# A change to a kernel

A Trainium2 kernel in raw Bass. Each change is traced through the code before it is run; then its result is given, and at the end why.

## The inputs

From the reference program:

~~~python
kernel_name = 'mk_macaron_d2_jaxref_r8_35ed95'
~~~

The reference program's inputs, by name, type and shape:

~~~text
L0_attn_x: float32 [8, 256, 256]
L0_attn_w_qkv: float32 [256, 768]
L0_attn_w_proj: float32 [256, 256]
L0_ffn_w1: float32 [1024, 256]
L0_ffn_b1: float32 [1024]
L0_ffn_w2: float32 [256, 1024]
L0_ffn_b2: float32 [256]
L1_attn_w_qkv: float32 [256, 768]
L1_attn_w_g: float32 [256, 256]
L1_attn_w_proj: float32 [256, 256]
L1_attn_gn_weight: float32 [256]
L1_attn_gn_bias: float32 [256]
L1_ffn_gate_w: float32 [626, 256]
L1_ffn_gate_b: float32 [626]
L1_ffn_vector_pool: float32 [625, 33, 256]
~~~

## The kernel

This version passes the check below. Parts that the changes do not touch are left out, as marked.

~~~python
from contextlib import ExitStack
import concourse.bass as bass
import numpy as np
from concourse import mybir
P = 128
NB, T, D = 8, 256, 256
H, HD = 16, 16
F = 1024
NV, NL, LAYER = 625, 33, 16
KT = D // P
TT = T // P
FT = F // P
# ... lines 13 to 26 left out
AX = mybir.AxisListType
RMAX = bass.bass_isa.ReduceOp.max
RADD = bass.bass_isa.ReduceOp.add
XN_SCALE = 1024.0
# ... lines 31 to 35 left out
NORM_OF = {("ffn", 0): 0, ("project", 0): 1, ("ffn", 1): 2, ("gate", 0): 3, ("project", 1): 4, ("gate", 1): 5}
UPDATE_OF = {("ffn", 0): 0, ("output", 0): 1, ("ffn", 1): 2, ("gate", 0): 3, ("output", 1): 4, ("gate", 1): 5}
def constants():
# ... lines 39 to 49 left out
    scale = grow[None, :].astype(np.float64) ** (t[:, None] / f(512.0)).astype(np.float64)
# ... lines 51 to 62 left out
        e, part, d = row // 64, (row % 64) // HD, row % HD
# ... lines 64 to 75 left out
def macaron_kernel(nc, a, out, schedule=SCHEDULE):
    ctx = ExitStack()
    with ctx:
# ... lines 79 to 82 left out
        def part(arena, start, shape, dt=F32):
            n = int(np.prod(shape)) * (2 if dt in (F16, BF16) else 4) // 4
            v = arena[:, start // 4:start // 4 + n]
            if dt != F32:
                v = v.bitcast(dt)
            names = "abcde"[:len(shape)]
            return v.rearrange(f"p ({' '.join(names)}) -> p {' '.join(names)}",
                               **{c: s for c, s in zip(names, shape)})
        x = sb("x", [P, NB * TT, D])
        turned_x = sb("turned_x", [P, 2 * TT * D + 2 * KT * T])
        xn = part(turned_x, 0, [2, TT, D])
# ... lines 94 to 99 left out
        ident = sb("ident", [P, P])
# ... lines 101 to 108 left out
        table = sb("table", [P, 2 * 2 * KT * T])
# ... lines 110 to 118 left out
        vout = part(vouts, 0, [NB * TT, D])
# ... lines 120 to 138 left out
        xh = part(late, 8192, [2, KT, T], F16)
# ... lines 140 to 149 left out
        mx = part(table, 4096, [2, TT, H])
        mrest = part(table, 4352, [TT, H])
# ... lines 152 to 160 stand in the diff
        found = sb("found", [P, 2, TT, 8], U32)
        safe = sb("safe", [P, 2, TT, 1], U32)
# ... lines 163 to 167 left out
        def sc(i):
            return small[:, i:i + 1]
        H_SCALE, Y_SCALE, S_SCALE = 0, 1, (2, 3)
        ps = ctx.enter_context(nc.psum_tensor("ps", [P, 8, 512], F32))
        def bank(i, *shape):
            v = ps[:, i, :]
            if not shape:
                return v
            names = "abcd"[:len(shape)]
            return v.rearrange(f"p ({' '.join(names)}) -> p {' '.join(names)}",
                               **{c: s for c, s in zip(names, shape)})
        tr_bank = bank(0, KT, T)
# ... lines 180 to 186 left out
        x_ready, norm_step, var_ready, rstd_ready, xn_ready, turned, xT_ready = (
            sem(n) for n in ("x_ready", "norm_step", "var_ready", "rstd_ready", "xn_ready", "turned", "xT_ready"))
# ... lines 189 to 196 left out
        vaug_ready, pv_done, o_kept, o_turned, recip_done, normed = (
            sem(n) for n in ("vaug_ready", "pv_done", "o_kept", "o_turned", "recip_done", "normed"))
        rs_done, masked, copied, centre_step, centred, squared, rooted, scaled, gate_step, gated = (
            sem(n) for n in ("rs_done", "masked", "copied", "centre_step", "centred", "squared",
                             "rooted", "scaled", "gate_step", "gated"))
        out_copied, out_turned, oT_ready, out_done = (sem(n) for n in ("out_copied", "out_turned", "oT_ready", "out_done"))
        sc_done, sc_kept, top_step, index_ready, keep_ready, keep_step, keep_added = (
            sem(n) for n in ("sc_done", "sc_kept", "top_step", "index_ready", "keep_ready", "keep_step", "keep_added"))
# ... lines 205 to 207 left out
        def wait(eng, s, value):
            if not (isinstance(value, int) and value <= 0):
                eng.wait_ge(s, value + (1 if s in from_one else 0))
        def wait_apart(eng, s, value):
            wait(eng, s, value)
            eng.nop(nofuse=True)
        def pipeline(eng, step):
            step(0, 0, 0)
            with eng.Fori(0, NB // 2 - 1) as i:
                step(i * 2 + 1, 1, i)
                step(i * 2 + 2, 0, i + 1)
            step(NB - 1, 1, NB // 2 - 1)
            step(NB, 0, NB // 2)
# ... lines 221 to 227 left out
        def following(b):
            return not isinstance(b, int) or b + 1 < NB
        def present(b):
            return not isinstance(b, int) or b < NB
        def preceding(b):
            return not isinstance(b, int) or b >= 1
        def tiles(b):
            return bass.ds(b * TT, TT)
        def tile(b, j):
# ... lines 237 to 242 stand in the diff
            for s in from_one:
                sp.sem_inc(s, 1)
            x_d = a["L0_attn_x"].rearrange("b (j p) d -> p (b j) d", p=P)
            sp.dma_start(ident[:], a["c_ident"]).then_inc(in_ident, 16)
# ... lines 247 to 256 left out
            def attention_weights(r):
                if r == 1:
                    wait(sp, x_ready, 2 * NB)
# ... lines 260 to 276 left out
            if ("gate", 1) in schedule:
                wait(sp, gated, NB)
# ... lines 279 to 281 left out
            with sp.Fori(0, NB) as b:
                wait(sp, x_ready, b + (last * NB + 1))
                sp.dma_start(out_d[:, tiles(b), :], x[:, tiles(b), :]).then_inc(stored, 16)
            sp.wait_ge(stored, 16 * NB)
        @block.tensor
        def _(pe):
            def turn(n, p):
                wait(pe, xn_ready, n + 1)
                wait(pe, xT_ready, n)
                for k in range(KT):
# ... lines 292 to 297 stand in the diff
                    n = b + r * NB
                    wait(pe, xT_ready, b + (l * NB + 1))
                    wait(pe, xl_ready, n + 1)
                    if r == 0 and isinstance(b, int) and b == 0:
# ... lines 302 to 310 left out
                def down(b, p):
# ... lines 312 to 314 left out
                    wait(pe, x_ready, b + u * NB)
                    for q in range(2):
                        wait(pe, hl_done, n * 2 + (q + 1))
                        for j in range(TT):
                            for ft in range(FT // 2 * q, FT // 2 * (q + 1)):
                                for hx in (hh, hl):
# ... lines 321 to 330 stand in the diff
                        down(b - 1, 1 - p)
                pipeline(pe, step)
            def project(r):
                l = NORM_OF["project", r]
# ... lines 335 to 339 left out
                def heads(b, p):
                    n = b + r * NB
                    wait(pe, xT_ready, b + (l * NB + 1))
# ... lines 343 to 356 left out
                def stacks(b, p):
                    n = b + r * NB
                    wait(pe, rl_ready, n + 1)
                    for s in range(8):
# ... lines 361 to 364 left out
                        for i in range(2):
                            for lo, src in enumerate((rh, rl)):
# ... lines 367 to 373 stand in the diff
                    if following(b):
                        turn(b + (l * NB + 1), 1 - p)
                    if preceding(b):
                        stacks(b - 1, 1 - p)
                    if present(b):
                        if r == 0:
                            tokens(wqkv, 2 * D, b, p)
                        else:
                            tokens(wqkv, 2 * D, b * 2 + NB, p)
                            tokens(wg, 0, b * 2 + (NB + 1), p)
                pipeline(pe, step)
# ... lines 385 to 387 left out
            def turn_heads(b, p, r, tile_of=range(TT)):
                n = b + r * NB
                wait(pe, o_kept, n * QUADS + QUADS)
                for j in tile_of:
                    if r == 0:
                        if j == 0:
                            wait(pe, mT_ready, b + 2 if following(b) else NB)
                        wait(pe, normed, b * 2 + j)
                    else:
                        wait(pe, centred, b * 2 + j)
                    for q in range(QUADS):
                        m = nc.tensor.transpose(bank(7)[:, q * P:(q + 1) * P], oT[:, p, q, j * P:(j + 1) * P], ident[:])
                    m.then_inc(o_turned, 1)
# ... lines 401 to 494 left out
            def retain():
# ... lines 496 to 506 left out
                def weigh(b, p, q):
                    wait(pe, masked, b * 8 + (2 * q + 2))
                    wait(pe, copied, b * 4 + (q + 1))
                    values(b, p, q, 1)
                stacks_done(1)
# ... lines 512 to 527 stand in the diff
                def turn_out(b, p):
                    n = b + r * NB
                    wait(pe, out_copied, n + 1)
                    wait(pe, oT_ready, n)
                    for k in range(KT):
                        for j in range(TT):
                            m = nc.tensor.transpose(tr_bank[:, k, j * P:(j + 1) * P], xn[:, p, j, k * P:(k + 1) * P], ident[:])
                    m.then_inc(out_turned, 1)
                turn_out(0, 0)
                def step(b, p, h):
                    if following(b):
# ... lines 539 to 544 stand in the diff
                                m = nc.tensor.matmul(bank(1 + p, TT, D)[:, j, :], xT[:, p, k, j * P:(j + 1) * P],
                                                     wproj[:, k, :], start=(k == 0), stop=(k == KT - 1))
                        m.then_inc(out_done, 1)
                pipeline(pe, step)
            def gate(r):
                l = NORM_OF["gate", r]
# ... lines 551 to 557 stand in the diff
                        wait(pe, xT_ready, b + (l * NB + 1))
                        for j in range(TT):
                            wait(pe, sc_kept, n * 2 + (j - 1))
                            for half in range(2):
                                dst = bank(1 + 2 * j + half)[:, 0:NSH]
# ... lines 563 to 566 left out
                                m = nc.tensor.matmul(dst, three[:], gateb[:, cols], start=False, stop=True)
# ... lines 568 to 575 stand in the diff
                elif name == "project":
                    project(r)
                elif name == "attend":
                    attend()
                elif name == "retain":
# ... lines 581 to 583 left out
                else:
                    gate(r)
        @block.scalar
        def _(act):
            copy = nc.scalar.activation
# ... lines 589 to 599 stand in the diff
                    wait(act, hl_done, n * 2 - 2)
                    for q in range(FT // 2):
                        wait(act, h_done, n * 4 + (q + 1))
                        for f2 in range(2):
                            ft = 2 * q + f2
# ... lines 605 to 616 stand in the diff
                if r == 0:
                    act.wait_ge(zeroed, 2)
                def high(b, p):
# ... lines 620 to 622 left out
                    nc.scalar.activation(rh[:, p], turn1, ACT.Copy).then_inc(rh_ready, 1)
                def stacks(b):
                    n = b + r * NB
                    for s in range(8):
                        which, pair = s // 4, 2 * (s % 4)
                        wait(act, picked, n * 8 + (s + 1))
                        if which == 0:
                            m = nc.scalar.activation(qstack[:, bass.ds(b, 1), pair:pair + 2, :], bank(6 + s % 2, 2, T), ACT.Copy)
                        else:
                            m = nc.scalar.activation(kstack[0:64, bass.ds(b, 1), pair:pair + 2, 0, :],
                                                     bank(6 + s % 2, 2, T)[0:64], ACT.Copy)
                        m.then_inc(stacked_act, 1)
# ... lines 635 to 641 stand in the diff
                    if preceding(b):
                        stacks(b - 1)
                    if present(b):
                        high(b, p)
                        if r == 0:
                            keep(vout, ACT.Copy, b, b)
                        else:
                            keep(vout, ACT.Copy, b, b * 2 + NB)
                            keep(silug, ACT.Silu, b, b * 2 + (NB + 1))
                pipeline(act, step)
            def keep_heads(b, p, q, r):
                n = b + r * NB
                wait(act, pv_done, n * QUADS + (q + 1))
                if q == 0:
                    wait(act, o_turned, n * 2 - 2)
                if r == 0:
                    m = nc.scalar.activation(oT[:, p, q, :], bank(6)[:, 0:T], ACT.Copy)
                else:
                    m = nc.scalar.activation(oT[:, p, q, :], bank(6)[:, 0:T], ACT.Copy, scale=sc(S_SCALE[1]))
                m.then_inc(o_kept, 1)
            def attend():
                def keep_max(b, p):
                    wait(act, m_turned, b + 1)
                    nc.scalar.activation(mT[0:3 * H, p, :], bank(7)[0:3 * H, :].bitcast(BF16)[:, 0:T], ACT.Copy).then_inc(mT_ready, 1)
                def exps(b, q, tile_of=range(TT)):
                    for j in tile_of:
                        wait(act, st_done, b * 8 + (2 * q + j + 1))
                        wait(act, pv_done, b * QUADS + (q - 1))
                        nc.scalar.activation(probs[:, q % 2, j], ps[:, 2 + 2 * j:4 + 2 * j, :].rearrange("p a (b n) -> p (a b) n", b=2),
                                             ACT.Exp, scale=sc(S_SCALE[0])).then_inc(exp_done, 1)
# ... lines 672 to 688 left out
                pipeline(act, step)
            def retain():
                def past(b, q):
# ... lines 692 to 721 stand in the diff
                    wait(act, out_turned, b + (r * NB + 1))
                    nc.scalar.activation(xT[:, p], tr_bank, ACT.Copy).then_inc(oT_ready, 1)
                keep_out(0, 0)
# ... lines 725 to 730 stand in the diff
                def keeping(b, p):
                    wait(act, keep_ready, b + (r * NB + 1))
                    for j in range(TT):
                        xj = x[:, tile(b, j), :]
# ... lines 735 to 741 stand in the diff
                        for j in range(TT):
                            wait(act, sc_done, n * 2 + (j + 1))
                            wait(act, top_step, n * 7 + (2 * j - 4))
                            nc.scalar.activation(scores[:, j, :].rearrange("p (a n) -> p a n", a=2),
                                                 ps[:, 1 + 2 * j:3 + 2 * j, 0:NSH], ACT.Copy).then_inc(sc_kept, 1)
                            if j == 0 and following(b):
                                keep_turned(b + (l * NB + 1), 1 - p)
                            if j == 0 and preceding(b):
# ... lines 750 to 755 stand in the diff
            for raw, over, s, i in ((w1raw, over1, in_w1, 8), (w2raw, over2, in_w2, 9)):
# ... lines 757 to 762 stand in the diff
                elif name == "project":
                    project(r)
                elif name == "attend":
# ... lines 766 to 773 left out
        def _(dve):
# ... lines 775 to 819 left out
            def attention_setup(r):
# ... lines 821 to 833 left out
                V.tensor_scalar(t, t, sc(27), None, ALU.mult).then_inc(att_scaled, 1)
            def moments(l, b, p, free=None):
# ... lines 836 to 841 left out
                else:
                    wait(dve, x_ready, b + ((l - 1) * NB + 1))
# ... lines 844 to 851 left out
                V.tensor_scalar(ve[:, p, :], mv[:, p, :, 1], LN_EPS, None, ALU.add).then_inc(var_ready, 1)
            def normalise(l, b, p):
                n = b + l * NB
                wait(dve, rstd_ready, n + 1)
                wait(dve, turned, n - 1)
                for j in range(TT):
                    m = V.tensor_scalar(xn[:, p, j, :], x[:, tile(b, j), :], mv[:, p, j, 0:1], rstd[:, p, j:j + 1],
                                        ALU.subtract, ALU.mult)
                m.then_inc(xn_ready, 1)
# ... lines 861 to 866 stand in the diff
                    wait(dve, xT_ready, b + (l * NB + 1))
                    V.scalar_tensor_tensor(out=xl[:, p], in0=tr_bank, scalar=XN_SCALE, in1=xh[:, p],
                                           op0=ALU.mult, op1=ALU.subtract).then_inc(xl_ready, 1)
                def gelu_low(b, p):
                    n = b + r * NB
                    wait(dve, y_done, n - 1)
                    for q in range(2):
                        wait(dve, hh_done, n * 2 + (q + 1))
                        fs = slice(FT // 2 * q, FT // 2 * (q + 1))
                        V.scalar_tensor_tensor(out=hl[:, p, fs, :], in0=hf[:, p, fs, :], scalar=sc(H_SCALE), in1=hh[:, p, fs, :],
                                               op0=ALU.mult, op1=ALU.subtract).then_inc(hl_done, 1)
                def add(b):
# ... lines 879 to 881 left out
                    for j in range(TT):
                        xj = x[:, tile(b, j), :]
# ... lines 884 to 890 stand in the diff
                def step(b, p, h):
                    if following(b):
                        norm(l, b + 1, 1 - p)
                        low(b + 1, 1 - p)
                    if r == 0 and isinstance(b, int) and b == 0:
# ... lines 896 to 908 stand in the diff
                    wait(dve, rl_ready, n)
                    for i, (dst, table) in enumerate(((turn1, 0), (turn2, 1)) * 2):
                        which = i // 2
                        wait(dve, projected, n * 4 + (i + 1))
                        V.tensor_tensor(dst[:, which], bank(1 + i, KT, T), tables[:, table, which], ALU.mult).then_inc(multiplied, 1)
# ... lines 914 to 917 left out
                def stacks(b):
                    n = b + r * NB
                    for s in range(4, 8):
# ... lines 921 to 927 stand in the diff
                    if present(b):
                        multiply(b)
                    if preceding(b):
                        stacks(b - 1)
                    if present(b):
                        low(b, p)
                pipeline(dve, step)
            def attend():
                def maxima(b, p, lo, hi):
                    for s in range(lo, hi):
                        j, pair = s // PAIRS, s % PAIRS
                        wait(dve, s_done, b * 16 + (s + 1))
                        V.tensor_reduce(mx[:, p, j, 2 * pair:2 * pair + 2], bank(s % 2, 2, T), AX.X, ALU.max).then_inc(max_done, 1)
# ... lines 941 to 949 left out
                def divide(b, tile_of):
                    for j in tile_of:
                        wait(dve, o_turned, b * 2 + (j + 1))
                        heads = bank(7, H, 32)
                        V.reciprocal(recip.unsqueeze(2), heads[:, :, HD:HD + 1]).then_inc(recip_done, 1)
                        wait(dve, recip_done, b * 2 + (j + 1))
                        V.tensor_tensor(vout[:, tile(b, j), :].rearrange("p a (h d) -> p (a h) d", h=H), heads[:, :, 0:HD],
                                        recip.unsqueeze(2).to_broadcast([P, H, HD]), ALU.mult).then_inc(normed, 1)
                maxima(0, 0, 0, 16)
                max_parts(0, 0)
                def step(b, p, h):
                    if following(b):
                        maxima(b + 1, 1 - p, 0, 8)
                    if preceding(b):
                        divide(b - 1, (0,))
                    if following(b):
                        maxima(b + 1, 1 - p, 8, 14)
                    if preceding(b):
                        divide(b - 1, (1,))
                    if following(b):
                        maxima(b + 1, 1 - p, 14, 16)
                        max_parts(b + 1, 1 - p)
                pipeline(dve, step)
            def retain():
                def mask(b, q):
                    for i, j in ((0, 0), (2, 1)):
                        wait(dve, rs_done, b * 12 + (3 * q + i + 1))
                        if j == 0:
# ... lines 978 to 1000 stand in the diff
                    V.tensor_tensor(gfix, gve, ginv, ALU.mult).then_inc(centre_step, 1)
                    wait(dve, centre_step, b * 12 + 9)
                    V.tensor_tensor(gfix, gfix, ginv, ALU.mult).then_inc(centre_step, 1)
                    wait(dve, centre_step, b * 12 + 10)
                    V.tensor_scalar(gfix, gfix, -0.5, 1.5, ALU.mult, ALU.add).then_inc(centre_step, 1)
# ... lines 1006 to 1012 stand in the diff
                    if present(b):
# ... lines 1014 to 1032 stand in the diff
                        V.tensor_tensor(xb, bank(1 + p, TT, D), xb, ALU.add).then_inc(x_ready, 1)
                pipeline(dve, step)
            def gate(r):
                l, u = NORM_OF["gate", r], UPDATE_OF["gate", r]
                def best(b, p, j):
# ... lines 1038 to 1041 left out
                    wait_apart(dve, x_ready, b + (u * NB - 1))
# ... lines 1043 to 1048 left out
                def choose(b, p):
# ... lines 1050 to 1052 left out
                    V.tensor_scalar(keep[:, p, 0, :], found[:, p, :, 0], float(NV), 0.5, ALU.is_equal, ALU.mult).then_inc(top_step, 1)
                    wait(dve, top_step, n * 7 + 6)
                    V.tensor_scalar(keep[:, p, 1, :], keep[:, p, 0, :], -1.0, 0.5, ALU.mult, ALU.add)
                    V.tensor_tensor(kept_by[:], saved[:, 1, :], keep[:, p, 0, :], ALU.mult).then_inc(top_step, 1)
                    wait(dve, top_step, n * 7 + 7)
                    V.tensor_scalar(kept_scale[:, p, :], kept_by[:], 1.0, None, ALU.add)
                    V.scalar_tensor_tensor(out=kept_shift[:, p, :], in0=saved[:, 0, :], scalar=-1.0, in1=kept_by[:],
                                           op0=ALU.mult, op1=ALU.mult).then_inc(keep_ready, 1)
                def add(b, p, h):
# ... lines 1062 to 1064 left out
                    for j in range(TT):
                        xj = x[:, tile(b, j), :]
# ... lines 1067 to 1073 stand in the diff
                    if present(b):
                        save(b, p)
                        if more:
                            moments(l, b + 2, p, (b + r * NB) * 7 + 1)
                        best(b, p, 0)
                        if more:
# ... lines 1080 to 1096 stand in the diff
                elif name == "retain":
                    retain()
                elif name == "output":
                    output(r)
                else:
                    gate(r)
        @block.gpsimd
        def _(pool):
            G = nc.gpsimd
# ... lines 1106 to 1111 stand in the diff
                    n = b + r * NB
                    wait(pool, y_done, n - 1)
                    for q in range(2):
                        wait_apart(pool, gelu_done, n * 4 + (2 * q + 2))
                        fs = slice(FT // 2 * q, FT // 2 * (q + 1))
                        G.tensor_scalar(hh[:, p, fs, :], hf[:, p, fs, :], sc(H_SCALE), 1.0, ALU.mult, ALU.mult).then_inc(hh_done, 1)
                def bias(b):
                    n = b + r * NB
# ... lines 1120 to 1126 stand in the diff
                    if following(b):
                        root(b + (l * NB + 1), 1 - p)
                    if r == 0 and isinstance(b, int) and b == 0:
                        late_setup()
# ... lines 1131 to 1136 stand in the diff
                G.partition_all_reduce(sc(16), sc(10), P, RMAX).then_inc(spread, 1)
                for i in range(2):
                    pool.wait_ge(abs_summed, i + 1)
                    G.partition_all_reduce(sc(20 + i), sc(8 + i), P, RADD).then_inc(spread, 1)
            def late_setup():
                G.memset(vaug[:].rearrange("p a b c d -> p (a b c d)"), 1.0).then_inc(zeroed, 1)
# ... lines 1143 to 1146 left out
                G.memset(kst[:], 0.0).then_inc(zeroed, 1)
            def spread_max(r):
                pool.wait_ge(maxed, 2 + r)
# ... lines 1150 to 1156 stand in the diff
                    if present(b):
                        n = b + r * NB
                        wait(pool, multiplied, n * 4 + 4)
                        G.tensor_tensor(turn1, turn1, turn2, ALU.add).then_inc(roped, 1)
                pipeline(pool, step)
            def augment(b, p, r):
# ... lines 1163 to 1165 left out
                G.tensor_copy(vaug[:, p, :, :, 0:HD].rearrange("p j h d -> p (j h) d"),
                              vout[:, tiles(b), :].rearrange("p j (h d) -> p (j h) d", h=H)).then_inc(vaug_ready, 1)
            def attend():
                augment(0, 0, 0)
                def step(b, p, h):
                    if following(b):
# ... lines 1172 to 1179 stand in the diff
                    G.tensor_tensor(y, y, for_both(gnw), ALU.mult).then_inc(gate_step, 1)
                    wait(pool, gate_step, b * 2 + 1)
                    G.tensor_tensor(y, y, for_both(gnb), ALU.add).then_inc(gate_step, 1)
                    wait_apart(pool, gate_step, b * 2 + 2)
                    G.tensor_tensor(vout[:, tiles(b), :], y, silug[:, tiles(b), :], ALU.mult).then_inc(gated, 1)
                augment(0, 0, 1)
                pool.wait_ge(in_gn, 48)
                def step(b, p, h):
# ... lines 1188 to 1209 stand in the diff
                def gather(b, p):
                    n = b + r * NB
                    wait(pool, x_ready, b + (u * NB - 1))
                    wait_apart(pool, index_ready, n + 1)
# ... lines 1214 to 1241 stand in the diff
    a = {n: np.ascontiguousarray(inputs[n]) for n in (
        "L0_attn_x", "L0_attn_w_qkv", "L0_attn_w_proj", "L0_ffn_b2", "L1_attn_w_qkv", "L1_attn_w_g",
# ... lines 1244 to 1262 left out
~~~

## The check

Each version is built for the chip and then run in the instruction-level simulator with its race detector on. The run must end, and the outputs must be finite and agree with the reference within bounds. A version can fail by a data race, a semaphore race, a deadlock, NaN or inf, wrong values, a read of memory that it has not written, or a refusal by the build. The simulator fills memory that was never written with NaN and refuses most reads of bytes that still belong to an earlier tile.

## Change 1, to the kernel above

~~~diff
--- before.py
+++ after.py
@@ -152,9 +152,9 @@
         mparts = sb("mparts", [P, 2, TT, 3, H], BF16)
         mT = sb("mT", [P, 2, T], BF16)
         recip = part(table, 4608, [H])
-        gsum, gneg, gvar, gve, groot, ginv, gfix, grstd = (part(table, 4672 + 128 * i, [TT, H]) for i in range(8))
-        yc = part(table, 0, [TT, H, HD])
-        ysq = part(table, 2048, [TT, H, HD])
+        gsum, gneg, gvar, gve, groot, ginv, gfix, grstd = (part(table, 6144 + 128 * i, [TT, H]) for i in range(8))
+        yc = part(table, 0, [2, TT, H, HD])
+        ysq = part(table, 4096, [TT, H, HD])
         scores = part(work, 0, [TT, NS])
         repl = part(work, 8192, [2, TT, D])
         top = sb("top", [P, TT, 8])
@@ -237,6 +237,9 @@
             return bass.ds(b * TT + j, 1)
         def flat(ap):
             return ap
+        def next_norm(name, r):
+            later = schedule[schedule.index((name, r)) + 1:][:1]
+            return [(n, NORM_OF[n, i]) for n, i in later if (n, i) in NORM_OF]
         block = ctx.enter_context(nc.Block())
         @block.sync
         def _(sp):
@@ -292,6 +295,9 @@
                     for j in range(TT):
                         m = nc.tensor.transpose(tr_bank[:, k, j * P:(j + 1) * P], xn[:, p, j, k * P:(k + 1) * P], ident[:])
                 m.then_inc(turned, 1)
+            def turn_next(name, r):
+                for _, l in next_norm(name, r):
+                    turn(l * NB, 0)
             def ffn(r):
                 l, u = NORM_OF["ffn", r], UPDATE_OF["ffn", r]
                 def up(b, p):
@@ -321,10 +327,11 @@
                                     m = nc.tensor.matmul(bank(5 + j)[:, 0:D], hx[:, p, ft, j * P:(j + 1) * P], w2q[:, ft, :],
                                                          start=(ft == 0 and hx is hh), stop=(ft == FT - 1 and hx is hl))
                     m.then_inc(y_done, 1)
-                turn(l * NB, 0)
                 def step(b, p, h):
                     if present(b):
                         up(b, p)
+                    else:
+                        turn_next("ffn", r)
                     if following(b):
                         turn(b + (l * NB + 1), 1 - p)
                     if preceding(b):
@@ -367,7 +374,6 @@
                                 m = nc.tensor.matmul(bank(6 + s % 2, 2, T)[:, i, :], pick[:, which, lo, i0 + i, :],
                                                      src[:, p, which, c, :], start=(lo == 0), stop=(lo == 1))
                         m.then_inc(picked, 1)
-                turn(l * NB, 0)
                 def step(b, p, h):
                     if present(b):
                         heads(b, p)
@@ -512,16 +518,21 @@
                 def step(b, p, h):
                     if present(b):
                         scores_T(b, p, 0)
+                    if preceding(b):
+                        weigh(b - 1, 1 - p, 3)
+                    if present(b):
                         scores_T(b, p, 1)
+                    if preceding(b):
+                        turn_heads(b - 1, 1 - p, 1, (0,))
+                    if present(b):
                         weigh(b, p, 0)
-                    if preceding(b):
-                        turn_heads(b - 1, 1 - p, 1)
-                    if present(b):
                         scores_T(b, p, 2)
+                    if preceding(b):
+                        turn_heads(b - 1, 1 - p, 1, (1,))
+                    if present(b):
                         weigh(b, p, 1)
                         scores_T(b, p, 3)
                         weigh(b, p, 2)
-                        weigh(b, p, 3)
                 pipeline(pe, step)
             def output(r):
                 u = UPDATE_OF["output", r]
@@ -539,6 +550,8 @@
                         turn_out(b + 1, 1 - p)
                     if present(b):
                         wait(pe, oT_ready, b + (r * NB + 1))
+                        if isinstance(b, int) and b == NB - 1:
+                            turn_next("output", r)
                         wait(pe, x_ready, b + (u * NB - 1))
                         for j in range(TT):
                             for k in range(KT):
@@ -551,7 +564,6 @@
                 if r == 0:
                     pe.wait_ge(gate_bias_set, 1)
                 pe.wait_ge(in_gatew, 16 * (r + 1))
-                turn(l * NB, 0)
                 def step(b, p, h):
                     if present(b):
                         n = b + r * NB
@@ -568,8 +580,11 @@
                             m.then_inc(sc_done, 1)
                             if j == 0 and following(b):
                                 turn(b + (l * NB + 1), 1 - p)
+                    else:
+                        turn_next("gate", r)
                 pipeline(pe, step)
             pe.wait_ge(constants_set, 1)
+            turn(0, 0)
             for name, r in schedule:
                 if name == "ffn":
                     ffn(r)
@@ -589,11 +604,14 @@
             def keep_turned(n, p):
                 wait(act, turned, n + 1)
                 nc.scalar.activation(xT[:, p], tr_bank, ACT.Copy).then_inc(xT_ready, 1)
+            def parts(n, p):
+                wait(act, turned, n + 1)
+                nc.scalar.activation(xh[:, p], tr_bank, ACT.Copy, scale=XN_SCALE).then_inc(xT_ready, 1)
+            def keep_next(name, r):
+                for following_name, l in next_norm(name, r):
+                    (parts if following_name == "ffn" else keep_turned)(l * NB, 0)
             def ffn(r):
                 l = NORM_OF["ffn", r]
-                def parts(b, p):
-                    wait(act, turned, b + (l * NB + 1))
-                    nc.scalar.activation(xh[:, p], tr_bank, ACT.Copy, scale=XN_SCALE).then_inc(xT_ready, 1)
                 def gelu(b, p):
                     n = b + r * NB
                     wait(act, hh_done, n * 2 - 2)
@@ -605,12 +623,13 @@
                             m = nc.scalar.activation(hf[:, p, ft, :], bank(1 + q, 2, T)[:, f2, :], ACT.Gelu,
                                                      bias=b1s[:, ft:ft + 1], scale=1.0 / XN_SCALE)
                         m.then_inc(gelu_done, 1)
-                parts(0, 0)
                 def step(b, p, h):
                     if present(b):
                         gelu(b, p)
-                    if following(b):
-                        parts(b + 1, 1 - p)
+                    else:
+                        keep_next("ffn", r)
+                    if following(b):
+                        parts(b + (l * NB + 1), 1 - p)
                 pipeline(act, step)
             def project(r):
                 l = NORM_OF["project", r]
@@ -635,7 +654,6 @@
                 def keep(dst, func, b, m0):
                     wait(act, vg_done, m0 + 1)
                     nc.scalar.activation(dst[:, tiles(b), :], bank(5, TT, D), func).then_inc(vg_kept, 1)
-                keep_turned(l * NB, 0)
                 def step(b, p, h):
                     if following(b):
                         keep_turned(b + (l * NB + 1), 1 - p)
@@ -692,30 +710,33 @@
                     wait(act, rs_done, b * 12 + (3 * q + 2))
                     wait(act, pv_done, b * QUADS + (NB * QUADS + q - 1))
                     nc.scalar.activation(probs[:, q % 2, 0, :, P:T], bank(3 * (q % 2) + 1, 4, P), ACT.Copy).then_inc(copied, 1)
-                def square(b):
-                    wait(act, scaled, b)
-                    for j in range(TT):
-                        wait(act, centred, b * 2 + (j + 1))
-                        nc.scalar.activation(ysq[:, j], yc[:, j], ACT.Square).then_inc(squared, 1)
+                def square(b, p, j):
+                    wait(act, centred, b * 2 + (j + 1))
+                    nc.scalar.activation(ysq[:, j], yc[:, p, j], ACT.Square).then_inc(squared, 1)
                 def root_of_variance(b):
                     wait(act, centre_step, b * 12 + 7)
                     nc.scalar.activation(groot, gve, ACT.Sqrt).then_inc(rooted, 1)
                 def step(b, p, h):
                     if present(b):
                         past(b, 0)
+                    if preceding(b):
+                        keep_heads(b - 1, 1 - p, 3, 1)
+                    if present(b):
                         past(b, 1)
                         keep_heads(b, p, 0, 1)
                     if preceding(b):
-                        square(b - 1)
+                        square(b - 1, 1 - p, 0)
                     if present(b):
                         past(b, 2)
                         keep_heads(b, p, 1, 1)
+                    if preceding(b):
+                        square(b - 1, 1 - p, 1)
+                    if present(b):
                         past(b, 3)
+                        keep_heads(b, p, 2, 1)
                     if preceding(b):
                         root_of_variance(b - 1)
-                    if present(b):
-                        keep_heads(b, p, 2, 1)
-                        keep_heads(b, p, 3, 1)
+                nc.scalar.activation(sc(29), ident[:, 0:1], ACT.Sqrt)
                 pipeline(act, step)
             def output(r):
                 def keep_out(b, p):
@@ -725,6 +746,8 @@
                 def step(b, p, h):
                     if following(b):
                         keep_out(b + 1, 1 - p)
+                    elif present(b):
+                        keep_next("output", r)
                 pipeline(act, step)
             def gate(r):
                 l = NORM_OF["gate", r]
@@ -735,7 +758,6 @@
                         m = nc.scalar.activation(xj, xj, ACT.Identity, bias=kept_shift[:, p, j:j + 1],
                                                  scale=kept_scale[:, p, j:j + 1])
                     m.then_inc(keep_added, 1)
-                keep_turned(l * NB, 0)
                 def step(b, p, h):
                     if present(b):
                         n = b + r * NB
@@ -750,6 +772,7 @@
                                 keeping(b - 1, 1 - p)
                     else:
                         keeping(b - 1, 1 - p)
+                        keep_next("gate", r)
                 pipeline(act, step)
             act.sem_inc(stacked_act, 2)
             act.sem_inc(stacked_dve, 2)
@@ -757,6 +780,7 @@
                 act.wait_ge(s, 16)
                 nc.scalar.activation(over.rearrange("p a b -> p (a b)"), raw.rearrange("p a b -> p (a b)"), ACT.Abs,
                                      accum_out=sc(i)).then_inc(abs_summed, 1)
+            parts(0, 0)
             for name, r in schedule:
                 if name == "ffn":
                     ffn(r)
@@ -861,6 +885,9 @@
             def norm(l, b, p):
                 moments(l, b, p)
                 normalise(l, b, p)
+            def norm_next(name, r):
+                for _, l in next_norm(name, r):
+                    norm(l, 0, 0)
             def ffn(r):
                 l = NORM_OF["ffn", r]
                 def low(b, p):
@@ -884,7 +911,6 @@
                         m = V.scalar_tensor_tensor(out=xj, in0=bank(5 + j)[:, 0:D].unsqueeze(1), scalar=sc(Y_SCALE), in1=xj,
                                                    op0=ALU.mult, op1=ALU.add)
                     m.then_inc(x_ready, 1)
-                norm(l, 0, 0)
                 if r == 0:
                     first_setup()
                 low(0, 0)
@@ -896,13 +922,16 @@
                         second_setup()
                     if present(b):
                         gelu_low(b, p)
+                    else:
+                        norm_next("ffn", r)
+                    if isinstance(b, int) and b == NB - 1:
+                        attention_setup(r)
                     if preceding(b):
                         add(b - 1)
                 pipeline(dve, step)
             def project(r):
                 l = NORM_OF["project", r]
                 if r == 0:
-                    attention_setup(0)
                     dve.wait_ge(zeroed, 2)
                 def multiply(b):
                     n = b + r * NB
@@ -921,7 +950,6 @@
                         pair = 2 * (s % 4)
                         wait(dve, picked, n * 8 + (s + 1))
                         V.tensor_copy(kstack[64:P, bass.ds(b, 1), pair:pair + 2, 1, :], bank(6 + s % 2, 2, T)[64:P]).then_inc(stacked_dve, 1)
-                norm(l, 0, 0)
                 def step(b, p, h):
                     if following(b):
                         norm(l, b + 1, 1 - p)
@@ -978,23 +1006,21 @@
                             wait(dve, pv_done, b * QUADS + (NB * QUADS + q - 1))
                         V.tensor_tensor(probs[:, q % 2, j, :, 0:P], bank(3 * (q % 2) + i, 4, P),
                                         causal.unsqueeze(1).to_broadcast([P, 4, P]), ALU.mult).then_inc(masked, 1)
-                def centre(b):
-                    wait(dve, gated, b)
-                    for j in range(TT):
-                        wait(dve, o_turned, b * 2 + (2 * NB + j + 1))
-                        heads = bank(7, H, 32)[:, :, 0:HD]
-                        V.tensor_reduce(gsum[:, j], heads, AX.X, ALU.add).then_inc(centre_step, 1)
-                        wait(dve, centre_step, b * 12 + (2 * j + 1))
-                        V.tensor_scalar(gneg[:, j], gsum[:, j], -1.0 / HD, None, ALU.mult).then_inc(centre_step, 1)
-                        wait(dve, centre_step, b * 12 + (2 * j + 2))
-                        V.tensor_tensor(yc[:, j], heads, gneg[:, j].unsqueeze(2).to_broadcast([P, H, HD]), ALU.add).then_inc(centred, 1)
+                def centre(b, p, j):
+                    wait(dve, o_turned, b * 2 + (2 * NB + j + 1))
+                    heads = bank(7, H, 32)[:, :, 0:HD]
+                    V.tensor_reduce(gsum[:, j], heads, AX.X, ALU.add).then_inc(centre_step, 1)
+                    wait(dve, centre_step, b * 12 + (2 * j + 1))
+                    V.tensor_scalar(gneg[:, j], gsum[:, j], -1.0 / HD, None, ALU.mult).then_inc(centre_step, 1)
+                    wait(dve, centre_step, b * 12 + (2 * j + 2))
+                    V.tensor_tensor(yc[:, p, j], heads, gneg[:, j].unsqueeze(2).to_broadcast([P, H, HD]), ALU.add).then_inc(centred, 1)
                 def variance(b):
                     for j in range(TT):
                         wait(dve, squared, b * 2 + (j + 1))
                         V.tensor_reduce(gvar[:, j], ysq[:, j], AX.X, ALU.add).then_inc(centre_step, 1)
                     wait(dve, centre_step, b * 12 + 6)
                     V.tensor_scalar(gve, gvar, 1.0 / HD, LN_EPS, ALU.mult, ALU.add).then_inc(centre_step, 1)
-                def scale(b):
+                def scale(b, p):
                     wait(dve, rooted, b + 1)
                     V.reciprocal(ginv, groot).then_inc(centre_step, 1)
                     wait(dve, centre_step, b * 12 + 8)
@@ -1006,7 +1032,8 @@
                     wait(dve, centre_step, b * 12 + 11)
                     V.tensor_tensor(grstd, ginv, gfix, ALU.mult).then_inc(centre_step, 1)
                     wait(dve, centre_step, b * 12 + 12)
-                    y = yc.rearrange("p j h d -> p (j h) d")
+                    wait_apart(dve, gated, b)
+                    y = yc[:, p].rearrange("p j h d -> p (j h) d")
                     V.tensor_tensor(y, y, grstd.rearrange("p j h -> p (j h)").unsqueeze(2).to_broadcast([P, TT * H, HD]),
                                     ALU.mult).then_inc(scaled, 1)
                 def step(b, p, h):
@@ -1014,19 +1041,35 @@
                         mask(b, 0)
                         mask(b, 1)
                     if preceding(b):
-                        centre(b - 1)
+                        centre(b - 1, 1 - p, 0)
                     if present(b):
                         mask(b, 2)
                     if preceding(b):
+                        centre(b - 1, 1 - p, 1)
+                    if present(b):
+                        mask(b, 3)
+                    if preceding(b):
                         variance(b - 1)
-                    if present(b):
-                        mask(b, 3)
-                    if preceding(b):
-                        scale(b - 1)
+                        scale(b - 1, 1 - p)
                 dve.wait_ge(in_gn, 48)
                 pipeline(dve, step)
             def output(r):
-                def step(b, p, h):
+                def fetch(b, p):
+                    n = b + r * NB
+                    if r == 1:
+                        wait(dve, gated, b + 1)
+                    wait(dve, out_turned, n - 1)
+                    V.tensor_copy(xn[:, p], vout[:, tiles(b), :]).then_inc(out_copied, 1)
+                wait(dve, o_turned, 2 * (r * NB + NB - 1))
+                if r == 0:
+                    wait(dve, normed, 2 * NB)
+                fetch(0, 0)
+                def step(b, p, h):
+                    if following(b):
+                        fetch(b + 1, 1 - p)
+                    elif present(b):
+                        wait(dve, out_turned, r * NB + NB - 1)
+                        norm_next("output", r)
                     if present(b):
                         wait(dve, out_done, b + (r * NB + 1))
                         xb = x[:, tiles(b), :]
@@ -1067,7 +1110,6 @@
                         m = V.scalar_tensor_tensor(out=xj, in0=repl[:, p, j, :].unsqueeze(1), scalar=keep[:, p, 1, j:j + 1], in1=xj,
                                                    op0=ALU.mult, op1=ALU.add)
                     m.then_inc(x_ready, 1)
-                norm(l, 0, 0)
                 norm(l, 1, 1)
                 def step(b, p, h):
                     more = not isinstance(b, int) or b + 2 < NB
@@ -1080,17 +1122,18 @@
                             normalise(l, b + 2, p)
                         best(b, p, 1)
                         choose(b, p)
+                    else:
+                        norm_next("gate", r)
                     if preceding(b):
                         add(b - 1, 1 - p, h - 1 if p == 0 else h)
                 pipeline_by_two(dve, step)
             dve.wait_ge(in_ident, 16)
             V.tensor_copy(identb[:], ident[:]).then_inc(constants_set, 1)
+            norm(0, 0, 0)
             for name, r in schedule:
                 if name == "ffn":
                     ffn(r)
                 elif name == "project":
-                    if r == 1:
-                        attention_setup(1)
                     project(r)
                 elif name == "attend":
                     attend()
@@ -1106,6 +1149,9 @@
             def root(n, p):
                 wait(pool, var_ready, n + 1)
                 G.tensor_tensor(rstd[:, p, :], ve[:, p, :], powers[:], ALU.pow).then_inc(rstd_ready, 1)
+            def root_next(name, r):
+                for _, l in next_norm(name, r):
+                    root(l * NB, 0)
             def ffn(r):
                 l = NORM_OF["ffn", r]
                 def gelu_high(b, p):
@@ -1120,7 +1166,6 @@
                     wait(pool, xn_ready, b + (l * NB + 1))
                     xb = x[:, tiles(b), :]
                     G.tensor_tensor(xb, xb, b2h[:].unsqueeze(1).to_broadcast([P, TT, D]), ALU.add).then_inc(bias_added, 1)
-                root(l * NB, 0)
                 if r == 0:
                     setup()
                 def step(b, p, h):
@@ -1131,6 +1176,10 @@
                     if present(b):
                         gelu_high(b, p)
                         bias(b)
+                    else:
+                        root_next("ffn", r)
+                    if isinstance(b, int) and b == NB - 1:
+                        spread_max(r)
                 pipeline(pool, step)
             def setup():
                 pool.wait_ge(maxed, 1)
@@ -1150,7 +1199,6 @@
                 G.partition_all_reduce(sc(23), sc(22), P, RMAX).then_inc(spread, 1)
             def project(r):
                 l = NORM_OF["project", r]
-                root(l * NB, 0)
                 def step(b, p, h):
                     if following(b):
                         root(b + (l * NB + 1), 1 - p)
@@ -1172,8 +1220,8 @@
                         augment(b + 1, 1 - p, 0)
                 pipeline(pool, step)
             def retain():
-                def gating(b):
-                    y = yc.rearrange("p j h d -> p j (h d)")
+                def gating(b, p):
+                    y = yc[:, p].rearrange("p j h d -> p j (h d)")
                     def for_both(w):
                         return w.unsqueeze(1).to_broadcast([P, TT, D])
                     wait(pool, scaled, b + 1)
@@ -1188,22 +1236,7 @@
                     if following(b):
                         augment(b + 1, 1 - p, 1)
                     if preceding(b):
-                        gating(b - 1)
-                pipeline(pool, step)
-            def output(r):
-                def fetch(b, p):
-                    n = b + r * NB
-                    if r == 0:
-                        wait(pool, normed, b * 2 + 2)
-                    else:
-                        wait(pool, gated, b + 1)
-                    wait(pool, out_turned, n - 1)
-                    G.tensor_copy(xn[:, p], vout[:, tiles(b), :]).then_inc(out_copied, 1)
-                wait(pool, o_turned, 2 * (r * NB + NB - 1))
-                fetch(0, 0)
-                def step(b, p, h):
-                    if following(b):
-                        fetch(b + 1, 1 - p)
+                        gating(b - 1, 1 - p)
                 pipeline(pool, step)
             def gate(r):
                 l, u = NORM_OF["gate", r], UPDATE_OF["gate", r]
@@ -1214,28 +1247,29 @@
                     for j in range(TT):
                         G.indirect_dma_start(out=repl[:, p, j, :], out_offset=None, in_=a["rows"],
                                              in_offset=bass.IndirectOffsetOnAxis(ap=safe[:, p, j, :], axis=0)).then_inc(gathered[p], 16)
-                root(l * NB, 0)
                 root(l * NB + 1, 1)
                 def step(b, p, h):
                     if not isinstance(b, int) or b + 2 < NB:
                         root(b + (l * NB + 2), p)
                     if present(b):
                         gather(b, p)
+                    else:
+                        root_next("gate", r)
                 pipeline_by_two(pool, step)
             G.memset(powers[:], -0.5).then_inc(setup_pool, 1)
             pool.wait_ge(setup_pool, 1)
+            root(0, 0)
             for name, r in schedule:
                 if name == "ffn":
                     ffn(r)
                 elif name == "project":
-                    spread_max(r)
                     project(r)
                 elif name == "attend":
                     attend()
                 elif name == "retain":
                     retain()
                 elif name == "output":
-                    output(r)
+                    root_next("output", r)
                 elif name == "gate":
                     gate(r)
 def laid_out(inputs):
~~~

### Trace

1. Inventory, in diff order.
 - Buffers: `yc` gets two slots (table 0..4096), `ysq` moves to 4096..6144, and the `g*` statistics move to 6144..7168. `next_norm` is new.
 - PE: the leading `turn` of each phase moves into the phase before (ffn and gate at step NB, output at step NB-1, before its last matmuls). In retain, `weigh(.,3)` slips one step and `turn_heads` is split by tile.
 - ScalarE: `parts` is global, `keep_next` is added, `square` is per tile, and a warming Sqrt writes `sc(29)`.
 - VectorE: `norm_next` is added, `attention_setup` moves into ffn at b = NB-1, `centre` is split by tile, `scale` takes the slot `p` and the `gated` wait, and `fetch` arrives from Pool.
 - Pool: `root_next` is added, `spread_max` moves into ffn, and output's fetch is removed.

2. Space. `table` is 2·2·2·256 = 2048 floats = 8192 B. `yc` is 2·2·16·16·4 = 4096 B, `ysq` is 2048 B, and eight statistics of 128 B end at 7168. All fit. `mx`, `mrest` and `recip` lie under the new `ysq`, but only attend uses them. ScalarE's first `ysq` write waits for `centred`, raised by VectorE in the later retain phase. No clash in the printed lines.

3. Retain: is `yc[:, p]` overwritten before gating is done with it? `centre(b)` reuses the slot of b-2, which needs `gated` ≥ b-1. `scale(b-1)` ran earlier on VectorE with `wait_apart(dve, gated, b)` at argument b-1, hence gated ≥ b-1. For b=2 that is gated ≥ 1, so gating(0) is complete. Closed by that wait.

4. `ysq` has one slot, and `wait(act, scaled, b)` is gone. `square(b, p, j)` waits `centred` ≥ 2b+j+1. That comes from `centre(b, j)`, which follows `variance(b-1)` on VectorE; that variance's reads were awaited by `wait(dve, centre_step, b * 12 + 6)`. The count per tile is 4 from centre, 3 from variance and 5 from scale, which makes 12 and agrees with the constants.

5. Retain deadlock, middle trip b=3. PE does scores 0, then `weigh(2,3)`, which needs masked/copied from step 2. ScalarE's `past(3,0)` needs pv_done through (2,2), already issued by PE; then `keep_heads(2,3)` releases PE's `turn_heads(2, (0,))`. VectorE does mask 0 and 1, then `centre(2,0)`, which releases tile 1 (`centred` ≥ 5). Mask 2 needs pv (3,0), issued before tile 1's turn. Mask 3 needs pv (3,1), issued after it. At step 8, PE does `weigh(7,3)` and both turns. No cycle appears. The lines of `values` and of `augment`'s waits are left out.

6. ffn's end. At step 7 VectorE runs `attention_setup(r)` before `add(6)`. Pool reaches `spread_max` after `gelu_high(7)`, which needs y_done through tile 6. `down(6)` waits x_ready for adds through tile 5, done at VectorE step 6. So `maxed` and `spread` meet. The loads in `attention_weights` are partly left out.

7. `norm_next` at step 8 precedes `add(7)`, so `xn_ready` for the next phase no longer implies that ffn's banks 5 and 6 were read. Does project write them early? `heads(0)` comes first; `multiply` shows its results in banks 1 to 4, which ScalarE's `gelu` drained before `keep_next` raised `xT_ready`. Then `turn(b + (l * NB + 1), 1 - p)` waits for project's `norm(l, 1, 1)`, which VectorE issues after `add(7)`, and `tokens` comes after that. Bank 5 is covered. Gate 0 after ffn 1 writes its scores to banks 1 to 4, and nothing to 5 and 6.

8. Output's `fetch` on VectorE. `xn[:, p]` reuse waits `out_turned` n-1. For r=1, `wait(dve, gated, b + 1)` covers `vout`; for r=0, `normed` 2·NB does. At step 7, `out_turned` ≥ r·NB+7 covers slot 0 before `norm_next` rewrites it. On PE, `turn_next` follows `wait(pe, oT_ready, b + (r * NB + 1))`, so bank 0 has been drained.

9. The same question as step 7 for output's banks. Output accumulates into `bank(1 + p, TT, D)`: tile 6 in bank 1, tile 7 in bank 2. VectorE reads them in `V.tensor_tensor(xb, bank(1 + p, TT, D), xb, ALU.add)`. In `step(7)` VectorE now issues `norm_next("output", r)` before `wait(dve, out_done, ...)` and that add. So `xn_ready` proves that bank 1 was read (tile 6's add is earlier in the queue), but not bank 2.

10. Output 0 leads to ffn 1. `up(0)` waits `wait(pe, xl_ready, n + 1)`, raised by `low(0, 0)`, which VectorE issues after output's last add. That edge closes bank 2 for this transition.

11. Output 1 leads to gate 1, by the norm and update numbering (project 4, gate 5; updates 4, 5). Gate's PE code waits `in_gatew` ≥ 32, `xT_ready` ≥ 5·8+1 = 41, and `sc_kept` ≥ 8·2+(0-1) = 15. Then `dst = bank(1 + 2 * j + half)[:, 0:NSH]` gives bank 1, then bank 2, for j=0.
 - `xT_ready` 41 comes from `keep_next("output", 1)`. It depends on PE's early turn, which depends on `norm_next`, which precedes the bank 2 add.
 - `sc_kept` 15 was reached in gate 0.
 - `in_gatew` counts a weight load, with no printed edge from output 1's last add.
 - Output's own `wait(pe, x_ready, b + (u * NB - 1))` at b=7, u=4 is x_ready ≥ 38, only through tile 5's add.
 - `gate`'s remaining turn, for tile 1, stands after j=0's matmuls and `sc_done`.

12. Did the old code hold this edge? The deleted `turn(l * NB, 0)` in PE's gate needed `xn_ready` from the deleted `norm(l, 0, 0)` at the start of VectorE's gate, behind all of output's adds. Removing both lost the edge. Lines 563 to 566 are left out; they sit inside the half loop before the bias matmul, and no printed wait there names `x_ready`.

13. Consequence. After tile 7's last matmul raises `out_done`, VectorE begins reading bank 2 while PE may write gate scores to bank 2 for the same partitions. The Trainium skill's PSUM page says that engines are not arbitrated on one bank and quadrant, and that such access must be guarded by a semaphore. Bytes overlap as well: both start at column 0.

14. Remaining places. In gate 0 to project 1, banks 1 to 4 were drained by ScalarE before its `keep_next`, and `tokens` follows the tile 1 turn. `sc(29)` is a write with no printed reader; its column bound is not printed. The `late` aliases of `xh` are left out.

15. Weighing. Waits and counts otherwise resolve, so the run should reach output 1. There VectorE's read of bank 2 for tile 7 and PE's gate write to bank 2 have no ordering on any schedule. The forecast is that the race detector reports a data race on PSUM at the passage from output 1 to gate 1.

Verdict before the run: it fails with a data race (chance of passing: 8 in 100).

### Result

The version failed with a data race.

~~~text
PsumBankConflict: PSUM bank conflict (core 0): DVE READ(ps) and the earlier PE WRITE(ps) both use PSUM bank 2, partitions 0-31, and nothing orders them: the earlier instruction is PE instruction #4090 and engine DVE is only synchronized with PE instructions through #4084.
Prior Instruction I-5476 :  PE Matmult out=[dt.float32@ps_set+1024:[[4096, 128], [1, 313]]] in=[dt.bfloat16@gateb_set+313:[[626, 128], [1, 313]], dt.float16@three_set:[[128, 128], [1, 128]]] start_tensor_calc=False stop_tensor_calc=True tile_size=(128, 128) tile_position=(0, 0)  update:S[sc_done]++1
Current Instruction I-9378 : DVE TensorTensor wait:S[out_done]>=16 out=[dt.float32@x_set+3584:[[4096, 128], [1, 512]]] in=[dt.float32@ps_set+1024:[[4096, 128], [1, 512]], dt.float32@x_set+3584:[[4096, 128], [1, 512]]] op=AluOpType.add  update:S[x_ready]++1
~~~

## Trying a fix

Step 11 of the trace found this fault. PE #4090 is the bias matmul into ps+1024, bank 2, for j=0, half=1; I-9378, behind `out_done` >= 16, adds tile 7 (x+3584). Moving `norm` ahead of that add lost the edge; an `x_ready` wait before gate's matmuls must supply it.

~~~diff
--- before.py
+++ after.py
@@ -565,4 +565,5 @@
                     pe.wait_ge(gate_bias_set, 1)
                 pe.wait_ge(in_gatew, 16 * (r + 1))
+                wait(pe, x_ready, UPDATE_OF["gate", r] * NB)
                 def step(b, p, h):
                     if present(b):
~~~

For gate 1 the wait asks for `x_ready` 5 * 8 = 40, which is raised by output 1's add of tile 7, so the bank 2 read precedes the write. Its `out_done` 16 is already issued by PE, so no cycle arises. For gate 0 it asks for 24, the end of ffn 1's adds. VectorE raises these counts in order, so later increments are safe. The remaining risk is a fault in gate 1 that the stop concealed. Chance of passing: 88 in 100.

The patched version passed the check.

The run confirms that the wait orders tile 7's read of bank 2 before gate 1's matmuls, and that no fault stood behind it; the patched version was not run on a chip. The patch cures the fault and keeps the hoisted norms and turns. For gate 0 the wait for 24 is more than this conflict needs, and gives up the overlap of its scores with ffn 1's last add in banks 5 and 6. It was not tested apart from gate 1's.

## Why change 1 failed

The deciding rule is that two engines' accesses to one PSUM bank and quadrant need a semaphore between them; the Trainium skill's PSUM page says that the hardware does not arbitrate them. Before the change, PE's deleted `turn(l * NB, 0)` in gate waited for `xn_ready` from the deleted `norm(l, 0, 0)`, queued behind every output add.

A chip could be harmed too, by a collision or by scores overwriting the projection before the add (not run).

The trace in hindsight. The forecast was right. Steps 9, 11 and 12 decided it: `norm_next` no longer vouches for bank 2, and the deleted `turn` and `norm` were the edge.

One false detail: step 6 says `gelu_high(7)` "needs y_done through tile 6". The line is `wait(pool, y_done, n - 1)` with n = 7 for r = 0, so six tiles, 0 to 5. Its conclusion, that `maxed` and `spread` meet, survives.

The first result settles step 12's doubt over lines 563 to 566: nothing there orders bank 2. Neither run reported a conflict at the passages of steps 7 and 10, which agrees with those steps. Of these, only the passage from ffn 1 to gate 0 gets a wait from the patch, and the first run reported no conflict there without it. The patched version keeps the write to `sc(29)`, so step 14's unprinted bound held. Steps 5 and 6 rest in part on left-out lines.

To carry over. When a phase's first work is hoisted ahead of the previous phase's last reads, check for each PSUM bank that the next phase writes whether some semaphore that it waits on before that write is raised after the last read of that bank, and not before it.
